# A change to a kernel

A Trainium2 kernel in raw Bass. Each change is traced through the code before it is run; then its result is given, and at the end why.

## The inputs

From the reference program:

~~~python
kernel_name = 'mk_flamingo_gated_d2_seqx_r4_b286a4'
~~~

The reference program's inputs, by name, type and shape:

~~~text
x: float32 [4, 1024, 256]
ctx_1024: float32 [4, 77, 256]
mask_BxS_ff1: float32 [4, 1024]
mask_BxS2_ik0: int32 [4, 77]
g_xattn: float32 [2]
g_ffn: float32 [2]
L0_xattn_Ws: float32 [256, 256]
L0_xattn_W: float32 [256, 256]
L0_xattn_w: float32 [256, 1]
L0_xattn_b: float32 [1, 256]
L0_xattn_Wcw: float32 [1, 256]
L0_xattn_bcw: float32 [1]
L0_xattn_Wcb: float32 [1, 256]
L0_xattn_bcb: float32 [1]
L0_ffn_W: float32 [256, 256]
L0_ffn_b: float32 [256]
L0_ffn_lora_down: float32 [4, 100]
L0_ffn_lora_up: float32 [50, 4]
L0_ffn_down_aux: float32 [100, 256]
L0_ffn_up_aux: float32 [256, 50]
L1_xattn_Wq: float32 [256, 256]
L1_xattn_bq: float32 [256]
L1_xattn_Wk: float32 [256, 256]
L1_xattn_bk: float32 [256]
L1_xattn_Wv: float32 [256, 256]
L1_xattn_bv: float32 [256]
L1_xattn_Wo: float32 [256, 256]
L1_xattn_bo: float32 [256]
L1_ffn_router_w: float32 [16, 256]
L1_ffn_bias: float32 [16]
L1_ffn_gate_w: float32 [16, 256, 256]
L1_ffn_up_w: float32 [16, 256, 256]
L1_ffn_down_w: float32 [16, 256, 256]
L1_ffn_sh_gate_w: float32 [256, 512]
L1_ffn_sh_up_w: float32 [256, 512]
L1_ffn_sh_down_w: float32 [512, 256]
~~~

## The kernel

This version passes the check below. Parts that the changes do not touch are left out, as marked.

~~~python
from contextlib import ExitStack
from dataclasses import dataclass
import numpy as np
import concourse.bass as bass
from concourse import mybir
F32 = mybir.dt.float32
F16 = mybir.dt.float16
I32 = mybir.dt.int32
ALU = mybir.AluOpType
ACT = mybir.ActivationFunctionType
AX = mybir.AxisListType.X
P = 128
D = 256
KC = D // P
B, S, TXT = 4, 1024, 77
TOK = 512
NT = TOK // P
STEPS = B * S // TOK
# ... lines 19 to 27 left out
E, NG, EPG, TOPG, TOPK = 16, 4, 4, 2, 4
EX = E + 2
# ... lines 30 to 32 left out
HRING = 3
SETS = 2 * GRP
SLOTS = 3 * EX
# ... lines 36 to 43 left out
PRELUDE0 = [42, 43, 45, 47, 53]
PHASES = [NORM1, NORM1 + 1, NORM1T, FEAT, COPY]
BUSY = (10, 12, 18, 20, 31, 32, 33, 36, 37, 42, 48)
BUSY1 = (2, 12, 22, 24, 26, 28, 29, 31, 32, 33, 37)
TANH_SLOTS, TANH_SLOTS1 = ([i for i in range(1, SLOTS - 2) if i not in busy][:SETS] for busy in (BUSY, BUSY1))
KV0 = 20
KV_AT = {0: 0, 1: 1, 2: 2, 7: 3}
AHEAD = [b for s, b in KV_AT.items() if b and s < 2 * b + 1]
class Tile:
    def __init__(self, t):
        self.t, self.half = t, t % HALVES
    def at(self, per, k):
        return self.t * per + k
    def batch_at(self, per, k):
        return self.t // HALVES * per + k
    def batch(self):
        return self.t // HALVES
GROUPS = STEPS // 2
CHUNKS = 2 * NT
BLOCKS = 48
NPAIR = BLOCKS // 2
ROWS_G = BLOCKS * P
WORDS = NPAIR
PLACE = 4
XS = 47
SCATTER = 6
# ... lines 70 to 76 stand in the diff
D_LN2T, D_LIN, D_LN3T, D_Q, D_QLO, D_PEAK, D_SC, D_PV, D_OT, D_WO, D_LN4T = 0, 1, 0, 1, 1, 0, 0, 0, 1, 1, 0
P_SC = 1
D_SOFT, A_EXP, D_EXP, A_FILM, D_FILM = 0, 0, 0, 0, 0
D_COPY = 0
ADD_LAG = 9
ROWS_RING = 6
PIECES = 12
COMB_AT = [(6 * SLOTS, 5), (8 * SLOTS, 5), (10 * SLOTS, 5)]
@dataclass
class Unit:
    n: int
    at: int
    routed: bool
    tile: int = 0
    e: int = 0
    f: int = 0
    g: int = 0
    pair: int = 0
    r: int = 0
    entries: tuple = ()
    y_ps: tuple = ()
    y_used: tuple = ()
    bank: int = 0
    stored: int = 0
    late: bool = False
    kept: int = 0
def plan():
    units = []
    nxt = [0] * GROUPS
    def routed(s, u, g):
        p = nxt[g]
        nxt[g] += 1
# ... lines 109 to 124 stand in the diff
    freed = []
    for n, v in enumerate(units):
        v.n = n
        if v.routed:
            v.entries = (entries, entries + 1)
        elif v.f:
            v.entries = (entries,)
        entries += len(v.entries)
        v.bank = len(freed)
        v.late = v.routed and v.at >= LATE
        if v.routed or v.f:
            v.y_ps = (y_ps + 1, y_ps + 2)
            y_ps += 2
        if v.late:
            y_kept += 1
            v.kept = y_kept
            freed.append((True, y_kept))
        elif v.routed:
            y_used += 1
            v.y_used = (y_used,)
            freed.append((False, y_used))
        elif v.f:
            v.y_used = (y_used + 1, y_used + 2)
            y_used += 2
            freed += [(False, y_used - 1), (False, y_used)]
        if v.routed:
            stored[4 * v.late + n % 4] += 16
            v.stored = stored[4 * v.late + n % 4]
    assert nxt == [NPAIR] * GROUPS
    return units, freed
LATE = STEPS * SLOTS
# ... lines 156 to 170 left out
def scatter_slot(n, s):
    return SCATTER + (n // 4 * 3 if s < STEPS else n // 2)
# ... lines 173 to 180 left out
def preludes(i, sc):
    if sc is None or sc.t == STEPS - 1:
# ... lines 183 to 192 left out
def build(nc, a, out):
    ctx = ExitStack()
    with ctx:
# ... lines 196 to 204 left out
        y_dram = [nc.dram_tensor(f"y_rows{n}", [ROWS_G, D], F32, kind="Internal").ap() for n in range(GROUPS)]
        x_part = nc.dram_tensor("x_part", [STEPS, P, NT * D], F32, kind="Internal").ap()
# ... lines 207 to 236 left out
        xT_hi, xT_lo = sb("xT_hi", [P, KC, TOK], F16), sb("xT_lo", [P, KC, TOK], F16)
        eT_hi, eT_lo = sb("eT_hi", [P, KC, TOK], F16), sb("eT_lo", [P, KC, TOK], F16)
# ... lines 239 to 258 left out
        before = sb("before", [P, P], F16)
        ones = sb("ones", [P, P], F16)
        iota = sb("iota", [P, BLOCKS])
        grank = sb("grank", [P, CHUNKS, E])
        gw = sb("gw", [P, CHUNKS, E])
        sel = sb("sel", [P, CHUNKS, E], F16)
        slot_i = sb("slot_i", [P, 3, CHUNKS, TOPK], I32)
        wk = sb("wk", [P, 3, CHUNKS, TOPK])
# ... lines 267 to 300 left out
        pick = xn_flat[:, 0:TOPK * P].rearrange("p (k c e) -> p k c e", k=TOPK, c=CHUNKS)
        pick_w = xn_flat[:, TOPK * P:2 * TOPK * P].rearrange("p (k c e) -> p k c e", k=TOPK, c=CHUNKS)
        p0 = 2 * PAIRS
        over = work[:, p0:p0 + E * 8].rearrange("p (e j) -> p e j", e=E)
        lows = work[:, p0 + 128:p0 + 384].rearrange("p (e f) -> p e f", e=E)
        dest = work[:, p0 + 384:p0 + 512].rearrange("p (c e) -> p c e", c=CHUNKS)
        share, nblk, first, past = (work[:, p0 + 512 + E * n:p0 + 512 + E * (n + 1)] for n in range(4))
        slot_f = work[:, p0 + 576:p0 + 608].rearrange("p (c k) -> p c k", c=CHUNKS)
        owner = work[0:1, p0 + 608:p0 + 608 + BLOCKS]
        K_ahead = xg[:, :, :, :].rearrange("p a b c -> p (a b c)")[:, 0:2 * KC * PAIRS].rearrange("p (a k n) -> p a k n", a=2, k=KC)
        V_ahead = down[:, :, :, :, :].rearrange("p a b c d -> p (a b c d)")[:, 0:2 * PCH * KC * P].rearrange(
            "p (m a k n) -> p m a k n", m=PCH, a=2, k=KC)
        kv_dram = [nc.dram_tensor(f"kv_rows{b}", [P, 2 * KC * (PAIRS + PCH * P)], F16, kind="Internal").ap() for b in AHEAD]
        k_rows = [t[:, 0:2 * KC * PAIRS].rearrange("p (a k n) -> p a k n", a=2, k=KC) for t in kv_dram]
        v_rows = [t[:, 2 * KC * PAIRS:].rearrange("p (m a k n) -> p m a k n", m=PCH, a=2, k=KC) for t in kv_dram]
        rows_ring = [tanh_tiles[:, n // 2, 2 * (n % 2):2 * (n % 2) + 2].rearrange("p a (k d) -> p (a k) d", k=2) for n in range(2 * (HRING - 1))]
        rows_ring += [xscan[:, :, :], feat[:, :, :].rearrange("p c (k d) -> p (c k) d", k=2)]
        y_late = [tanh_tiles[:, HRING - 1, n] for n in range(4)]
        def store_rows(eng, v):
            rows = y_dram[v.g][v.pair * 2 * P:(v.pair + 1) * 2 * P, :].rearrange("(b p) d -> p b d", p=P)
            eng.dma_start(rows, y_rows(v).rearrange("p (b d) -> p b d", b=2)).then_inc(y_stored[4 * v.late + v.n % 4], 16)
        def y_rows(v):
            return y_late[v.n % 4] if v.late else y_out[v.n % 4]
        stage = [tile[:, n, :] for n in range(2)]
        stage += [down[:, n].rearrange("p a b c -> p (a b c)").bitcast(F32) for n in range(4)]
        stage += [xg[:, n].rearrange("p a b -> p (a b)").bitcast(F32) for n in range(2)]
        small_stage = [xs[:, h, 2 * n:2 * n + 2].rearrange("p t d -> p (t d)").bitcast(F32) for h in range(2) for n in range(2)]
        small_stage += [t[:, :, :].rearrange("p k t -> p (k t)").bitcast(F32) for t in (eT_hi, eT_lo)]
        RING = len(stage)
        wq_tmp, wo_tmp = (t[:, :, :].rearrange("p k t -> p (k t)").rearrange("p (h k d) -> p h k d", h=2, k=KC) for t in (qT_hi, qT_lo))
        psF = ctx.enter_context(nc.psum_tensor("psF", [P, 3, 512], F32))
        psE = ctx.enter_context(nc.psum_tensor("psE", [P, 3, 512], F32))
        psY = ctx.enter_context(nc.psum_tensor("psY", [P, 2, 512], F32))
        RHO = 2
        consts = sem("consts")
        x_loaded = [sem("x_loaded0"), sem("x_loaded1")]
        xscan_loaded = sem("xscan_loaded")
        part_stored = [sem("part_stored0"), sem("part_stored1")]
        xc_loaded = [sem("xc_loaded0"), sem("xc_loaded1")]
        xc_stored = [sem("xc_stored0"), sem("xc_stored1")]
        gathered, added, final_stored = sem("gathered"), sem("added"), sem("final_stored")
        rows_got = [sem(f"rows_got{n}") for n in range(ROWS_RING)]
        w_stored, w_lin_loaded, w_scan_loaded = sem("w_stored"), sem("w_lin_loaded"), sem("w_scan_loaded")
        xs_hi, xs_done = sem("xs_hi"), sem("xs_done")
        sel_ready, pos_ps, pos_read = sem("sel_ready"), sem("pos_ps"), sem("pos_read")
        slots_ready, ids_ready, scattered = sem("slots_ready"), sem("ids_ready"), sem("scattered")
        zero_filled = sem("zero_filled")
        xg_loaded = [sem(f"xg_loaded{n}") for n in range(XGRING)]
        y_stored = [sem(f"y_stored{n}") for n in range(8)]
        place_chain, add_chain = sem("place_chain"), sem("add_chain")
        ctx_loaded, text_loaded, wc_loaded, lora_loaded, rows_loaded = (
            sem(n) for n in ("ctx_loaded", "text_loaded", "wc_loaded", "lora_loaded", "rows_loaded"))
        small_loaded = [sem(f"small_loaded{n}") for n in range(6)]
        stage_loaded = [sem(f"stage_loaded{n}") for n in range(RING)]
        split_done = sem("split_done")
        down_stored = [sem(f"down_stored{n}") for n in range(4)]
        setup_pe, setup_dve, setup_act, setup_chain, pool_chain = (
            sem(n) for n in ("setup_pe", "setup_dve", "setup_act", "setup_chain", "pool_chain"))
# ... lines 359 to 364 left out
        xT_ps = sem("xT_ps")
        hi_ready = sem("hi_ready")
        lo_ready = sem("lo_ready")
# ... lines 368 to 408 left out
        def run(prelude, slot):
# ... lines 410 to 412 left out
            for s in range(LAST + 1):
                for i in range(SLOTS):
                    slot(i, s, Tile(s) if s < STEPS else None, Tile(s - 1) if 0 < s <= STEPS else None)
            for i in range(FINAL):
                slot(i, LAST + 1, None, None)
        def place_due(i, s):
            g = (s - 3) // 2
            return g if i == PLACE and s % 2 and 0 <= g < GROUPS else None
        def chunk_due(i, s, lag):
            for g, (start, every) in enumerate(COMB_AT):
                late = s * SLOTS + i - start - lag(g)
                if late >= 0 and late % every == 0 and late // every < CHUNKS:
                    return g, late // every, g * CHUNKS + late // every
            return None
        def gathers_before(n):
            return TOPK * ((n - CHUNKS) // ROWS_RING)
        def buffer(n):
            return (n - CHUNKS) % ROWS_RING
# ... lines 431 to 445 left out
        def _(sp):
# ... lines 447 to 450 left out
            def load_scan(st):
                if st.t:
                    sp.wait_ge(xn_scan, st.at(1, 0))
                if st.t == STEPS - 1:
                    sp.wait_ge(added, CHUNKS)
# ... lines 456 to 508 left out
            def slot(i, s, sc, st):
                T = s * SLOTS + i
                if st and i == 2:
                    if st.t == 0:
                        sp.wait_ge(w_stored, 64)
                    sp.wait_ge(feat_ps, min(s + 1, STEPS))
# ... lines 515 to 521 left out
                if st and i == 26 and s <= STEPS - 2:
# ... lines 523 to 541 left out
                if v and v.routed:
                    if v.r == 0:
                        sp.wait_ge(kv_saved, 48 * len(AHEAD))
                    if v.pair == 0:
                        sp.wait_ge(scattered, 16 * CHUNKS * TOPK * (v.g + 1))
# ... lines 547 to 574 left out
                if sc and 1 <= sc.t < STEPS - 1 and i == (44 if sc.t == STEPS - 2 else 3):
                    load_scan(Tile(s + 1))
                if 2 <= s < STEPS and i == 38:
# ... lines 578 to 580 left out
                if 2 <= s < STEPS and i == 43:
# ... lines 582 to 590 left out
                if due:
                    g, c, n = due
                    sp.wait_ge(added, n + 1)
                    sp.dma_start(ov[2 * g + c // NT][:, c % NT], xc[:, n % 2]).then_inc(xc_stored[n % 2], 16)
            run(None, slot)
            for c in range(CHUNKS):
                sp.wait_ge(added, (GROUPS - 1) * CHUNKS + c + 1)
                sp.dma_start(ov[2 * GROUPS - 2 + c // NT][:, c % NT], x[:, c // NT, c % NT]).then_inc(final_stored, 16)
            for n in range(2):
                sp.wait_ge(xc_stored[n], 16 * ((GROUPS - 1) * CHUNKS // 2))
            sp.wait_ge(final_stored, 16 * CHUNKS)
        @block.gpsimd
        def _(pool):
# ... lines 604 to 639 left out
            def gather(n):
                g, c = n // CHUNKS, n % CHUNKS
                if n >= CHUNKS + ROWS_RING:
                    pool.wait_ge(added, n - ROWS_RING + 1)
                dst = rows_ring[buffer(n)] if g else xscan
                for k in range(TOPK):
                    pool.indirect_dma_start(dst[:, k], None, y_dram[g],
                                            bass.IndirectOffsetOnAxis(ap=slot_i[:, g % 3, c, k:k + 1], axis=0)).then_inc(
                        rows_got[buffer(n)] if g else gathered, 16)
            def keep_pace(i, s):
                if s < STEPS:
                    pool.wait_ge(rho_part, rho_by(s, i - 1))
                elif s <= LAST:
                    pool.wait_ge(up_ps, ups_by(s * SLOTS + i - 3))
            def slot(i, s, sc, st):
                T = s * SLOTS + i
                if 2 <= s < STEPS + 2 and i == 0:
# ... lines 657 to 666 left out
                if st and i == XS:
                    mine = xs[:, st.half]
                    pool.wait_ge(xn_ready, st.at(3, 3))
                    if st.t >= 2:
                        pool.wait_ge(scattered, 16 * CHUNKS * TOPK * (st.t // 2))
# ... lines 672 to 675 left out
                if s % 2 and 0 <= g < GROUPS and i >= SCATTER:
# ... lines 677 to 684 left out
                    mine = [n for n in range(CHUNKS * TOPK) if scatter_slot(n, s) == i]
                    if mine:
                        keep_pace(i, s)
                    for n in mine:
                        c, k = n // TOPK, n % TOPK
# ... lines 690 to 692 left out
                if due:
                    g, c, n = due
                    if c == 0:
# ... lines 696 to 700 left out
                        else:
                            pool.wait_ge(rho_part, STEPS * SETS)
                    if g == 0 and n:
                        pool.wait_ge(added, n)
# ... lines 705 to 720 left out
            for m, count in enumerate(group_stored(GROUPS - 1)):
                pool.wait_ge(y_stored[m], count)
            for c in range(CHUNKS):
                gather((GROUPS - 1) * CHUNKS + c)
        @block.tensor
        def _(pe):
# ... lines 727 to 761 left out
                    for k in range(KC):
                        turn(psE[:, 2, 384 + k * E:384 + (k + 1) * E], rw_rows[0:E, k, :], E)
                    pe.matmul(psF[0:4, 0, 0:D], lora_dT[0:100, :], down_aux[0:100, :], start=True, stop=True).then_inc(setup_pe, 1)
                if part == 3:
                    pe.wait_ge(setup_dve, 4)
                    pe.matmul(psF[0:50, 0, 0:D], lora_uT[0:4, 0:50], lora1[0:4, :], start=True, stop=True).then_inc(setup_pe, 1)
                if part == 4:
                    pe.wait_ge(setup_dve, 5)
                    pe.wait_ge(small_loaded[1], 16)
                    wnat = small_stage[1].rearrange("p (o d) -> p o d", o=2)
                    for k in range(KC):
                        pe.matmul(psY[:, k, 0:D], lora2[0:50, k * P:(k + 1) * P], up_auxT[0:50, :], start=True, stop=False)
                        for o in range(2):
                            last = pe.matmul(psY[:, k, o * P:(o + 1) * P], wnat[:, o, k * P:(k + 1) * P], ident[:, :],
                                             start=False, stop=o == 1)
                    last.then_inc(setup_pe, 1)
            owners = {}
            def routed_product(out_, w_hi, w_lo, e, f, v, b):
                mine = slice(b * P, (b + 1) * P)
                n = v.r % XGRING
                return product(out_, [(w_hi[:, bass.ds(e, 1), k, f * P:(f + 1) * P].rearrange("p o d -> p (o d)"),
                                       w_lo[:, bass.ds(e, 1), k, f * P:(f + 1) * P].rearrange("p o d -> p (o d)"),
                                       xg[:, n, k, mine], xg[:, n, KC + k, mine]) for k in range(KC)])
            def gate_up(v, bank, w_hi, w_lo):
                if v.routed:
                    for b in range(2):
                        for f in range(2):
                            cols = slice((2 * b + f) * P, (2 * b + f + 1) * P)
                            last = routed_product(psE[:, bank, cols], w_hi, w_lo, owners[v.n][b], f, v, b)
                    return last
                return product(psE[:, bank], [(w_hi[:, v.e, k, v.f * P:(v.f + 1) * P], w_lo[:, v.e, k, v.f * P:(v.f + 1) * P],
                                               eT_hi[:, k], eT_lo[:, k]) for k in range(KC)])
            def addresses(v):
                if v.pair == 0:
                    pe.wait_ge(ids_ready, v.g + 1)
                word = pe.value_load(ids[0:1, v.g % 2, v.pair:v.pair + 1])
                owners[v.n] = [pe.snap((word >> (4 * b)) & 15, min_val=0, max_val=E - 1) for b in range(2)]
                for e in owners[v.n]:
                    for c in range(2 * KC):
                        pe.lower_val((e * (KC * D) + c * P) * 2)
            def gate(v):
                if v.n == 0:
                    pe.wait_ge(split_done, len(staged))
                if v.n >= 2:
                    pe.wait_ge(g_done, v.n - 1)
                if v.routed:
                    pe.wait_ge(xg_loaded[v.r % XGRING], 16 * (v.r // XGRING + 1))
                else:
                    pe.wait_ge(lo_ready, Tile(v.tile).at(8, 8))
                gate_up(v, 2 * v.n % 3, gate_hi, gate_lo).then_inc(gate_ps, 1)
            def up(v):
                if v.n >= 1:
                    pe.wait_ge(silu_done, v.n)
                gate_up(v, (2 * v.n + 1) % 3, up_hi, up_lo).then_inc(up_ps, 1)
                owners.pop(v.n, None)
            def down_part(v, b):
                if b == 0:
                    low_wait(pe, v.n)
                bank = v.bank if v.routed else v.bank + b
                if bank >= 2 and (b == 0 or not v.routed):
                    late, count = FREED[bank - 2]
                    if late:
# ... lines 824 to 840 left out
            def positions():
                chosen = sel[:, :, :].rearrange("p c e -> p (c e)")
                width = CHUNKS * E
                pe.matmul(psF[:, 1, 0:width], before[:, :], chosen, start=True, stop=False)
                for c in range(1, CHUNKS):
                    pe.matmul(psF[:, 1, c * E:width], ones[:, :], chosen[:, 0:width - c * E], start=False, stop=c == CHUNKS - 1)
                for c in range(CHUNKS):
                    last = pe.matmul(psF[:, 1, width:width + E], ones[:, :], sel[:, c], start=c == 0, stop=c == CHUNKS - 1)
# ... lines 849 to 862 left out
            def prelude(j, st):
# ... lines 864 to 872 left out
                if j == FEAT:
# ... lines 874 to 878 left out
                    for c in range(KC):
                        last = product(psF[:, c], [(W0h[:, k, c * P:(c + 1) * P], W0l[:, k, c * P:(c + 1) * P],
                                                    xT_hi[:, k], xT_lo[:, k]) for k in range(KC)])
# ... lines 882 to 893 left out
            def slot(i, s, sc, st):
                T = s * SLOTS + i
# ... lines 896 to 947 left out
                if i == SOFT:
                    pe.wait_ge(rhoT_ready, st.at(1, 1))
                    if st.t < STEPS - 1:
# ... lines 951 to 956 left out
                if i == LN2T:
# ... lines 958 to 962 left out
                    transpose_x(xT_ps)
                if i == LIN:
                    pe.wait_ge(lo_ready, st.at(8, 2))
                    if st.t:
                        pe.wait_ge(w_lin_loaded, 16 * 2 * st.t)
                    for t in range(NT):
                        last = product(psF[:, t // 2, t % 2 * D:t % 2 * D + D],
                                       [(xT_hi[:, k, t * P:(t + 1) * P], xT_lo[:, k, t * P:(t + 1) * P],
# ... lines 971 to 973 left out
                if i == LN3T:
                    pe.wait_ge(xn_ready, st.at(3, 2))
                    transpose_x(xT_ps)
                if i == QPROJ:
                    pe.wait_ge(lo_ready, st.at(8, 4))
                    pe.wait_ge(w_scan_loaded, 16 * min(2 * st.t + 1, 2 * STEPS - 2))
                    for c in range(KC):
                        product(psF[:, c], [(Wqh[:, k, c * P:(c + 1) * P], Wql[:, k, c * P:(c + 1) * P],
                                             xT_hi[:, k], xT_lo[:, k]) for k in range(KC)]).then_inc(q_ps, 1)
# ... lines 983 to 1019 left out
                    c = PV.index(i)
                    pe.wait_ge(p_lo_ready, st.at(2 * PCH, PCH * (c + 1)))
                    for t in range(NT):
                        cut, col = slice(t * P, (t + 1) * P), t % 2 * (P + HC)
                        for k in range(PCH):
                            rows = ROWS[k]
                            pe.matmul(psF[:, t // 2, col:col + P + HC], p_hi[0:rows, k, cut], V_hi[0:rows, k, c],
                                      start=k == 0, stop=False)
                            pe.matmul(psF[:, t // 2, col:col + P], p_hi[0:rows, k, cut], V_lo[0:rows, k, c],
                                      start=False, stop=False)
                            last = pe.matmul(psF[:, t // 2, col:col + P + HC], p_lo[0:rows, k, cut], V_hi[0:rows, k, c],
                                             start=False, stop=k == PCH - 1)
                    last.then_inc(pv_ps, 1)
                if i == OT:
                    pe.wait_ge(o_ready, st.at(2, 2))
                    transpose_x(xT_ps)
                if i == WO:
                    pe.wait_ge(lo_ready, st.at(8, 6))
                    pe.wait_ge(w_lin_loaded, 16 * (2 * st.t + 1))
                    for t in range(NT):
                        last = product(psF[:, t // 2, t % 2 * D:t % 2 * D + D],
                                       [(xT_hi[:, k, t * P:(t + 1) * P], xT_lo[:, k, t * P:(t + 1) * P],
                                         Woh[:, k, :], Wol[:, k, :]) for k in range(KC)])
                        if t % 2:
                            last.then_inc(wo_ps, 1)
                if i == LN4T:
                    pe.wait_ge(xn_ready, st.at(3, 3))
                    transpose_x(xT_ps)
                if i == ROUTE:
                    pe.wait_ge(lo_ready, st.at(8, 8))
                    for t in range(NT):
                        last = product(psF[:, 0, t * E:(t + 1) * E],
                                       [(eT_hi[:, k, t * P:(t + 1) * P], eT_lo[:, k, t * P:(t + 1) * P],
                                         RWh[:, k, :], RWl[:, k, :]) for k in range(KC)])
                    last.then_inc(logit_ps, 1)
            run(prelude, slot)
        @block.scalar
        def _(act):
            def high_half(dst, ready, per, n, st, done, last=0):
                if on_dve(last, st):
                    return
                for c in range(KC):
                    act.wait_ge(ready, st.at(per, 2 * n + c + 1))
                    act.copy(dst[:, c], psF[:, c]).then_inc(done, 1)
            def prelude(j, st):
                if j == NORM1T:
                    high_half(xT_hi, xT_scan, 2, 0, st, hi_scan, last=2)
            def scan(i, st):
                for s in range(SETS):
                    if i == tanh_slots(st)[s]:
                        g, c = s // 2, s % 2
                        if s == 0:
                            act.wait_ge(feat_ready, st.at(1, 1))
                        if s == 6 and st.t == 0:
                            act.wait_ge(rows_loaded, 128)
                            act.activation(gains[:, :], gains[:, :], ACT.Tanh).then_inc(setup_act, 1)
                        js = range(min(4, TXT - 4 * g))
                        n = st.at(SETS, s)
                        if n >= HRING:
                            act.wait_ge(rho_part, n - HRING + 1)
                        for j in js:
                            col = st.batch() * TXT + 4 * g + j
                            act.activation(tanh_tiles[:, n % HRING, j], feat[:, c], ACT.Tanh,
                                           bias=text_bias[:, c, col:col + 1]).then_inc(h_ready, 1)
            def slot(i, s, sc, st):
                T = s * SLOTS + i
# ... lines 1086 to 1113 left out
                if v and v.late:
                    if v.kept == 1:
                        act.wait_ge(rho_part, STEPS * SETS)
# ... lines 1117 to 1125 left out
                if i == SOFT + 1 + A_EXP:
                    act.wait_ge(sm_sub, st.at(1, 1))
                    act.activation(sm[:, 2], sm[:, 1], ACT.Exp).then_inc(sm_exp, 1)
                if i == FILM + A_FILM:
                    act.wait_ge(film_in, st.at(1, 1))
                    for n in range(2):
                        last = act.activation(film[:, n], film[:, n], ACT.Tanh, bias=bc_row[:, n:n + 1])
                    last.then_inc(film_ready, 1)
                if i == LN2T + A_LN2T:
                    high_half(xT_hi, xT_ps, 8, 0, st, hi_ready)
                if i == LN3T + A_LN3T:
                    high_half(xT_hi, xT_ps, 8, 1, st, hi_ready)
                if i == QPROJ + A_Q and not on_dve(0, st):
                    for c in range(KC):
                        act.wait_ge(q32_ready, st.at(2, c + 1))
                        act.copy(qT_hi[:, c], xn_t[:, c]).then_inc(q_hi, 1)
                if i == PEAKT + A_PEAKT:
                    act.wait_ge(peakT_ps, st.at(1, 1))
                    act.mul(peakT[0:32, :], psF[0:32, 0], -1.0).then_inc(peakT_ready, 1)
                for m in range(2 * PCH):
                    if i == SCORE_SLOTS[m] + A_SC:
                        k, rows = m % PCH, ROWS[m % PCH]
                        act.wait_ge(sc_ps, st.at(2 * PCH, m + 1))
                        if m >= 2:
                            act.wait_ge(p_lo_ready, st.at(2 * PCH, m - 1))
                        act.activation(p32[0:rows, m % 2], psF[0:rows, k % 2], ACT.Exp).then_inc(p_ready, 1)
                if i == OT + A_OT:
                    high_half(xT_hi, xT_ps, 8, 2, st, hi_ready)
                if i == LN4T + A_LN4T:
                    if st.t:
                        act.wait_ge(up_ps, OF_S[st.t - 1, EX - 1, 1].n + 1)
                    high_half(eT_hi, xT_ps, 8, 3, st, hi_ready)
                if i == ROUTE:
                    act.wait_ge(logit_ps, st.at(1, 1))
                    act.activation(rs[:, 0], psF[:, 0, 0:NT * E].rearrange("p (t e) -> p t e", t=NT), ACT.Tanh,
                                   scale=0.5).then_inc(score_ready, 1)
            run(prelude, slot)
        @block.vector
        def _(dve):
            su = Chain(dve, setup_chain)
            fr = Chain(dve, front_chain)
            rc = Chain(dve, route_chain)
            sn = Chain(dve, scan_chain)
            kv = Chain(dve, kv_chain)
            pl = Chain(dve, place_chain)
            ad = Chain(dve, add_chain)
            def split(ch, hi, lo, src):
                ch.link(dve.tensor_copy(hi, src))
                return dve.tensor_tensor(lo, src, hi, ALU.subtract)
            su.link(dve.memset(coef_w[:, :, :], 0.0))
            su.link(dve.memset(coef_b[:, :, :], 0.0))
            su.link(dve.memset(text_mask[:, :, :], -3e38))
            def by_slot(dst, src, op):
                whole = TXT // 4
                d = dst.rearrange("p (j i) -> p i j", j=4)
                op(d[:, 0:whole, :], src[:, 0:4 * whole].rearrange("p (i j) -> p i j", j=4))
                su.link(op(d[:, whole, 0:TXT - 4 * whole], src[:, 4 * whole:TXT]))
            def setup(part):
                if part == 0:
                    dve.wait_ge(setup_pe, 1)
                    dve.tensor_copy(ctxT, psE[:, 0:KC, 0:B * TXT]).then_inc(setup_dve, 1)
# ... lines 1187 to 1268 left out
            def low_half(hi, lo, ready, per, n, st, done, turned=xT_ps, last=0):
                for c in range(KC):
                    if on_dve(last, st):
                        dve.wait_ge(turned, st.at(per, 2 * n + c + 1))
                        dve.tensor_copy(hi[:, c], psF[:, c]).then_inc(ready, 1)
                    dve.wait_ge(ready, st.at(per, 2 * n + c + 1))
                    dve.tensor_tensor(lo[:, c], psF[:, c], hi[:, c], ALU.subtract).then_inc(done, 1)
# ... lines 1276 to 1321 left out
            def choose(st):
# ... lines 1323 to 1325 left out
                dve.tensor_scalar(sel[:, mine], grank[:, mine], float(TOPK), None, ALU.is_lt).then_inc(sel_ready, 1)
                rc.link(dve.tensor_scalar(rs[:, 8], grank[:, mine], float(TOPK), None, ALU.is_lt))
# ... lines 1328 to 1334 left out
            def place(g):
                n = g % 2
                cols = CHUNKS * E
# ... lines 1338 to 1346 left out
                dve.scalar_tensor_tensor(out=dest, in0=first.unsqueeze(1).to_broadcast([P, CHUNKS, E]), scalar=float(P),
                                         in1=psF[:, 1, 0:cols].rearrange("p (c e) -> p c e", c=CHUNKS),
# ... lines 1349 to 1358 left out
                if g >= 3:
                    dve.wait_ge(added, CHUNKS * (g - 2))
                two = owner.rearrange("p (w b) -> p w b", b=2)
                dve.scalar_tensor_tensor(out=ids[0:1, n], in0=two[:, :, 1], scalar=float(E), in1=two[:, :, 0],
                                         op0=ALU.mult, op1=ALU.add).then_inc(ids_ready, 1)
                dve.wait_ge(pos_read, g + 1)
                for k in range(TOPK):
                    dve.scalar_tensor_tensor(out=pick[:, k], in0=grank[:, :, :], scalar=float(k), in1=dest,
                                             op0=ALU.is_equal, op1=ALU.mult)
                    last = dve.scalar_tensor_tensor(out=pick_w[:, k], in0=grank[:, :, :], scalar=float(k), in1=gw[:, :, :],
                                                    op0=ALU.is_equal, op1=ALU.mult)
                pl.link(last)
                pl.link(dve.tensor_reduce(slot_f.rearrange("p c k -> p k c"), pick, AX, ALU.add))
                dve.tensor_copy(slot_i[:, g % 3], slot_f).then_inc(slots_ready, 1)
                pl.link(dve.tensor_reduce(wk[:, g % 3].rearrange("p c k -> p k c"), pick_w, AX, ALU.add))
            def add_shared(v, b):
                dve.wait_ge(y_ps, v.y_ps[b])
                if v.e > E:
                    dve.wait_ge(y_used, OF_S[v.tile, E, 1].y_used[b])
                xt = x[:, v.tile % 2, 2 * b:2 * b + 2].rearrange("p t d -> p (t d)")
                dve.scalar_tensor_tensor(out=xt, in0=psY[:, (v.bank + b) % 2], scalar=sh_scale[:, 0:1], in1=xt,
                                         op0=ALU.mult, op1=ALU.add).then_inc(y_used, 1)
            def keep_rows(v):
                dve.wait_ge(y_ps, v.y_ps[1])
                dve.tensor_copy(y_out[v.n % 4], psY[:, v.bank % 2]).then_inc(y_used, 1)
            def add_rows(dst, rows, g, c):
                for k in range(TOPK):
                    last = dve.scalar_tensor_tensor(out=dst, in0=rows[:, k], scalar=wk[:, g % 3, c, k:k + 1], in1=dst,
                                                    op0=ALU.mult, op1=ALU.add)
# ... lines 1388 to 1393 stand in the diff
                    moments(sn, xscan, scan_norm[:, st.half])
                if j == NORM1 + 1:
                    if st.t >= 2:
                        dve.wait_ge(xs_done, st.t - 1)
                    if st.t == 0:
                        setup(0)
                    normalise(sn, xscan, scan_norm[:, st.half], xn_scan)
                    if st.t == 0:
                        setup(6)
                if j == NORM1T:
                    low_half(xT_hi, xT_lo, hi_scan, 2, 0, st, lo_scan, turned=xT_scan, last=2)
                    if st.t == 0:
                        setup(1)
                if j == COPY:
                    if st.t:
                        dve.wait_ge(h_ready, st.at(2 * TXT, 0))
                    dve.wait_ge(feat_ps, st.at(1, 1))
                    dve.tensor_copy(feat[:, :, :], psF[:, 0:KC]).then_inc(feat_ready, 1)
            def scan(i, st):
                if st.t == 0:
                    if i in (0, 3, 6, 10):
                        setup((0, 3, 6, 10).index(i) + 2)
                    for n in range(len(staged) * i // (SLOTS - 3), min(len(staged) * (i + 1) // (SLOTS - 3), len(staged))):
                        split_expert(n)
            def slot(i, s, sc, st):
                T = s * SLOTS + i
                v = began(T, ADD)
                if v and not v.routed and v.f:
                    add_shared(v, 0)
                v = began(T, KEEP)
                if v and v.routed and not v.late:
                    keep_rows(v)
                elif v and v.f:
                    add_shared(v, 1)
                v = began(T, LOW)
                if v and v.n >= FIRST_LATE:
                    n = v.n % 4
                    dve.wait_ge(ghi_done, v.n + 1)
                    dve.tensor_tensor(hid_lo[:, n], tile[:, v.n % 2], hid_hi[:, n], ALU.subtract).then_inc(glo_late, 1)
                v = began(T, PROD)
                if v:
                    n = v.n % 2
                    dve.wait_ge(silu_done, v.n + 1)
                    dve.wait_ge(up_ps, v.n + 1)
                    dve.tensor_tensor(tile[:, n], tile[:, n], psE[:, (2 * v.n + 1) % 3], ALU.mult).then_inc(g_done, 1)
                if st and i == 0:
                    dve.wait_ge(rho_part, st.at(SETS, SETS))
                    dve.tensor_copy(rhoT, psF[:, RHO]).then_inc(rhoT_ready, 1)
                if 2 <= s < STEPS + 2 and i == CHOOSE:
# ... lines 1443 to 1448 stand in the diff
                due = chunk_due(i, s, add_lag)
                if due:
                    g, c, n = due
                    dve.wait_ge(xc_loaded[n % 2], 16 * (n // 2 + 1))
                    if g:
                        dve.wait_ge(rows_got[buffer(n)], 16 * (gathers_before(n) + TOPK))
                    else:
                        dve.wait_ge(gathered, 16 * TOPK * (n + 1))
                    add_rows(xc[:, n % 2], rows_ring[buffer(n)] if g else xscan, g, c).then_inc(added, 1)
                if sc:
                    scan(i, sc)
                for phase, nx in preludes(i, sc):
                    prelude(phase, nx)
                kst, k0 = kv_stage(i, s)
                if kst and k0 == -2:
                    t0 = kst.batch() * TXT
                    for dst, src in ((ctx8_hi, ctxT_hi), (ctx8_lo, ctxT_lo)):
                        for k2 in range(KC):
                            s = src[:, k2, bass.ds(t0, TXT)].unsqueeze(1).to_broadcast([P, HC, TXT])
                            last = dve.tensor_copy(dst[:, k2], s)
                    last.then_inc(ctx8_ready, 1)
                if kst and 0 <= k0 < KVN:
                    for n in range(2 * k0, min(2 * (k0 + 1), 9)):
                        lo, hi, tmp = kv_parts(kst, n)
                        dve.wait_ge(kv_ps, kst.batch_at(9, n + 1))
                        if n == 0 and kst.batch() in AHEAD[1:]:
# ... lines 1475 to 1548 left out
                if i == LN2T + D_LN2T:
                    low_half(xT_hi, xT_lo, hi_ready, 8, 0, st, lo_ready)
                    fr.link(dve.tensor_tensor(xt, xt, b1_row[:, :].unsqueeze(1).to_broadcast([P, NT, D]), ALU.add))
                if i == LN3T + D_LN3T:
                    low_half(xT_hi, xT_lo, hi_ready, 8, 1, st, lo_ready)
# ... lines 1554 to 1562 left out
                            dve.tensor_copy(qT_hi[:, c], xn_t[:, c]).then_inc(q_hi, 1)
                        dve.wait_ge(q_hi, st.at(2, c + 1))
                        dve.tensor_tensor(qT_lo[:, c], xn_t[:, c], qT_hi[:, c], ALU.subtract).then_inc(q_lo, 1)
                for u in range(8):
                    if i == PEAK_SLOTS[u] + D_PEAK:
                        dve.wait_ge(peak_ps, st.at(8, u + 1))
                        dve.tensor_reduce(peak[:, u // 2, HC * (u % 2):HC * (u % 2 + 1)].rearrange("p (b h) -> p b h", b=2),
                                          psF[:, 0:2, 0:PH].rearrange("p b (h t) -> p b h t", t=TXT), AX,
                                          ALU.max).then_inc(peak_used, 1)
                if i == PEAKT:
                    fr.link(dve.tensor_tensor(xt, xt, bo_row[:, :].unsqueeze(1).to_broadcast([P, NT, D]), ALU.add))
                for m in range(2 * PCH):
                    if i == SCORE_SLOTS[m] + D_SC:
                        k, rows = m % PCH, ROWS[m % PCH]
                        dve.wait_ge(p_ready, st.at(2 * PCH, m + 1))
                        dve.tensor_copy(p_hi[0:rows, k], p32[0:rows, m % 2]).then_inc(p_hi_ready, 1)
                if i - D_PV in PV:
                    c = PV.index(i - D_PV)
                    dve.wait_ge(pv_ps, st.at(2, c + 1))
                    pv = psF[:, 0:2, 0:2 * (P + HC)].rearrange("p b (t n) -> p b t n", t=2)
                    iv = inv[:, c].rearrange("p (b t) h -> p b t h", b=2)
                    fr.link(dve.reciprocal(iv, pv[:, :, :, P:P + HC]))
                    for t in range(NT):
                        last = dve.tensor_tensor(xn_o[:, c, t], pv[:, t // 2, t % 2, 0:P].rearrange("p (h d) -> p h d", h=HC),
                                                 inv[:, c, t].unsqueeze(2).to_broadcast([P, HC, DH]), ALU.mult)
                    last.then_inc(o_ready, 1)
                if i == OT + D_OT:
                    low_half(xT_hi, xT_lo, hi_ready, 8, 2, st, lo_ready)
                if i == LN4T + D_LN4T:
                    low_half(eT_hi, eT_lo, hi_ready, 8, 3, st, lo_ready)
# ... lines 1593 to 1602 stand in the diff
          "L0_ffn_down_aux", "L0_ffn_up_aux", "L1_xattn_Wq", "L1_xattn_bq", "L1_xattn_Wk", "L1_xattn_bk",
          "L1_xattn_Wv", "L1_xattn_bv", "L1_xattn_Wo", "L1_xattn_bo", "L1_ffn_router_w", "L1_ffn_bias",
          "L1_ffn_gate_w", "L1_ffn_up_w", "L1_ffn_down_w", "L1_ffn_sh_gate_w", "L1_ffn_sh_up_w",
          "L1_ffn_sh_down_w"]
def kernel(**inputs):
    import concourse.bacc as bacc
    from concourse.bass_utils import run_bass_kernel_spmd
    nc = bacc.Bacc("TRN2", target_bir_lowering=False, num_devices=1, dynamic_dma_scratch_size=4096)
    arrays, args = {}, {}
    for name in INPUTS:
        v = np.ascontiguousarray(inputs[name])
        arrays[f"in_{name}"] = v
        args[name] = nc.dram_tensor(f"in_{name}", v.shape, mybir.dt.from_np(v.dtype), kind="ExternalInput").ap()
    out = nc.dram_tensor("out_x", (B, S, D), F32, kind="ExternalOutput").ap()
    build(nc, args, out)
    r = run_bass_kernel_spmd(nc, [arrays], core_ids=[0])
    return r.results[0]["out_x"]
~~~

## The check

Each version is built for the chip and then run in the instruction-level simulator with its race detector on. The run must end, and the outputs must be finite and agree with the reference within bounds. A version can fail by a data race, a semaphore race, a deadlock, NaN or inf, wrong values, a read of memory that it has not written, or a refusal by the build. The simulator fills memory that was never written with NaN and refuses most reads of bytes that still belong to an earlier tile.

## Change 1, to the kernel above

~~~diff
--- before.py
+++ after.py
@@ -70,7 +70,10 @@
 XGRING = 3
 COMB = 5
 LAST = STEPS + 2
-FINAL = 12
+LAST_SHARED = 18
+HELD = 2 * NT
+FINAL = 3 * (LAST_SHARED + HELD) + 12 - SLOTS
+LAST_ADD = 3 * (LAST_SHARED + HELD // 2) + 11 - SLOTS
 SILU, PROD, HIGH, LOW, DOWN, ADD, KEEP, STORE = 1, 2, 3, 5, 8, 9, 10, 11
 BEHIND = 2
 A_LN2T, A_LN3T, A_OT, A_LN4T, A_Q, A_PEAKT, A_SC = 0, 0, 0, 0, 1, 0, 0
@@ -109,16 +112,19 @@
         units.append(Unit(len(units), s * SLOTS + 3 * u, True, g=g, pair=p, r=g * NPAIR + p))
     for s in range(2, LAST + 1):
         for u in range(6, 10):
-            if s - 2 < STEPS:
+            if s - 2 < STEPS - 2:
                 j = u - 6
                 units.append(Unit(len(units), s * SLOTS + 3 * u, False, tile=s - 2, e=E + j // 2, f=j % 2))
         for u in range(18 if s > STEPS else 16):
-            if 6 <= u < 10 and s < LAST:
+            if 6 <= u < 10 and s < STEPS or 8 <= u < 12 and STEPS <= s < LAST:
                 continue
             behind, now = (s - 5) // 2, (s - 3) // 2
             g = now if s % 2 == 0 or u >= 12 else behind
             if 0 <= g < GROUPS and nxt[g] < NPAIR and s >= 2 * g + 3:
                 routed(s, u, g)
+    for n in range(HELD):
+        j = n % NT
+        units.append(Unit(len(units), LAST * SLOTS + 3 * (LAST_SHARED + n), False, tile=STEPS - 2 + n // NT, e=E + j // 2, f=j % 2))
     units.sort(key=lambda v: v.at)
     entries = y_ps = y_used = y_kept = bank = 0
     stored = [0] * 8
@@ -1388,6 +1394,10 @@
                     if k < TOPK - 1:
                         ad.link(last)
                 return last
+            def add_last(c):
+                n = (GROUPS - 1) * CHUNKS + c
+                dve.wait_ge(rows_got[buffer(n)], 16 * (gathers_before(n) + TOPK))
+                add_rows(x[:, c // NT, c % NT], rows_ring[buffer(n)], GROUPS - 1, c).then_inc(added, 1)
             def prelude(j, st):
                 if j == NORM1:
                     dve.wait_ge(xscan_loaded, st.at(16, 16))
@@ -1443,6 +1453,8 @@
                     ex = Tile(s - 2)
                     dve.wait_ge(ranked, ex.at(1, 1))
                     choose(ex)
+                if s > LAST and i >= LAST_ADD and i % 3 == 0 and (i - LAST_ADD) // 3 < NT:
+                    add_last((i - LAST_ADD) // 3)
                 g = place_due(i, s)
                 if g is not None:
                     place(g)
@@ -1593,10 +1605,8 @@
                 if i in ROUTE_SLOTS:
                     route(ROUTE_SLOTS.index(i), st)
             run(prelude, slot)
-            for c in range(CHUNKS):
-                n = (GROUPS - 1) * CHUNKS + c
-                dve.wait_ge(rows_got[buffer(n)], 16 * (gathers_before(n) + TOPK))
-                add_rows(x[:, c // NT, c % NT], rows_ring[buffer(n)], GROUPS - 1, c).then_inc(added, 1)
+            for c in range(NT, CHUNKS):
+                add_last(c)
 INPUTS = ["x", "ctx_1024", "mask_BxS2_ik0", "g_xattn", "g_ffn",
           "L0_xattn_Ws", "L0_xattn_W", "L0_xattn_w", "L0_xattn_b", "L0_xattn_Wcw", "L0_xattn_bcw",
           "L0_xattn_Wcb", "L0_xattn_bcb", "L0_ffn_W", "L0_ffn_b", "L0_ffn_lora_down", "L0_ffn_lora_up",
~~~

### Trace

1. The diff, in order.
   - Constants: `LAST_SHARED` 18, `HELD` 8, a longer `FINAL`, a new `LAST_ADD`.
   - `plan()`: in-step shared units stop at tile 5. The routed skip becomes u 8..11 for s = 8 and 9. Eight shared units for tiles 6 and 7 go after the routed ones. They read `eT_hi`/`eT_lo`, write psE and psY, and count in `up_ps`, `silu_done`, `g_done`, `y_ps`, `y_used`.
   - New `add_last(c)`: waits `rows_got`, updates `x`, increments `added`.
   - DVE slot: calls `add_last` for c = 0..3 when s > LAST.
   - DVE tail: keeps c = 4..7 only.

2. Constants. B·S/TOK gives STEPS = 8. NT = 4, GROUPS = 4, CHUNKS = 8, NPAIR = 24, EX = 18, SLOTS = 54, LAST = 10. New FINAL = 3·26 + 12 − 54 = 36. LAST_ADD = 3·22 + 11 − 54 = 23. Held unit n starts at 540 + 54 + 3n = 594 + 3n, which is slot i = 3n of s = 11. The last is i = 21, with its KEEP at 31 and STORE at 32, so 36 final slots hold every stage.

3. Does `assert nxt == [NPAIR] * GROUPS` still hold?
   - Group 0: s=3 gives 4 units, s=4 gives 12, s=5 gives 8 behind, total 24.
   - Group 1: 4, 12, 8 from s = 5, 6, 7, total 24.
   - Group 2: s=7 gives 4. s=8 has u 0..7 and 12..15, so 12. s=9 has u 0..7 behind, so 8. Total 24.
   - Group 3: s=9 has u 12..17, so 6, and s=10 gives 18. Total 24.

   The plan is accepted. There are 96 routed and 32 shared units, n = 0..127. The held units sort last, as n = 120..127.

4. `add_last` trips: i ≥ 23, i % 3 == 0 and (i − 23)//3 < 4 give i = 24, 27, 30, 33 for c = 0, 1, 2, 3. These touch `x[:, 0, c]`, which is tile 6. Is the read of `x` ordered after the tile 6 shared adds on the same engine? The Trainium skill's VectorE page warns that program order does not make a same-engine read-after-write safe. Tile 6's second f=1 unit (n = 123) adds at i = 18 and 19. At i = 24 `add_shared` for n = 125, b = 0, waits `y_ps`. That product came after `down_part` consulted `FREED[bank - 2]`, which is the n = 123 b = 0 add. The b = 1 half follows at i = 25, ahead of c = 2 at i = 30. The exact wait sits in left-out lines after `late, count = FREED[bank - 2]`, but the bank indices fit.

5. Tail c = 4..7 reads `x[:, 1]`, written by n = 127 at i = 30 and 31. Between them stands `add_last(3)` at i = 33, with three `ad.link(last)` calls on later VectorE instructions. The skill states that VectorE's queue is strict FIFO, and `pl.link(last)` in `place` covers earlier instructions the same way. No fault is established here.

6. Gather ring: n = 30 waits `added` ≥ 25 and n = 31 waits ≥ 26. Those come from `add_last(0)` and `add_last(1)`, which need only gathers 24 and 25, which wait on `added` ≥ 19 and 20. No cycle lies here. The SP waits at the tail, `(GROUPS - 1) * CHUNKS + c + 1`, match increments 25..32 in the same order.

7. Operands of the held units. `gate_up` for a shared unit reads `eT_hi[:, k], eT_lo[:, k]`, and the buffers are declared `sb("eT_hi", [P, KC, TOK], F16), sb("eT_lo", [P, KC, TOK], F16)`: one tile's worth, no ring. Does anything write them between tile 6's normalisation and i = 0 of s = 11? `run` passes `Tile(s - 1)` as `st` for 0 < s ≤ 8, so tile 6's LN4T is at s = 7 and tile 7's LN4T at s = 8. Tile 7 therefore wants the same bytes three steps before the held tile 6 units read them.

8. What guards that overwrite? On the scalar queue:
   `if st.t: act.wait_ge(up_ps, OF_S[st.t - 1, EX - 1, 1].n + 1)`.
   - First trip, st.t = 1 at s = 2: it names tile 0, e = 17, f = 1, at s = 2, u = 9, slot 27. This is unchanged.
   - Middle trip, st.t = 6 at s = 7: it names tile 5, planned at s = 7, slot 27. This is unchanged.
   - Last trip, st.t = 7 at s = 8: it names tile 6, e = 17, f = 1. Before the change that unit was at s = 8, slot 27. Now it is held unit j = 3, n = 123, at 594 + 9 = 603. The wait becomes `up_ps` ≥ 124.

   The diff leaves this line and the single `eT` pair alone.

9. Can `up_ps` reach 124 while ScalarE stands at s = 8? `up(v)` on TensorE does `if v.n >= 1: pe.wait_ge(silu_done, v.n)`. Unit 123 needs `silu_done` ≥ 123, hence SILU of every unit up to 122. The SILU lines are left out. Even so, the same queue's slot s = 8 precedes its later program: units of s = 9 and s = 10 begin at T ≥ 486, and their SILU stage is at start + 1, after LN4T of s = 8 (T at most 485).

   If SILU belongs to ScalarE, TensorE stops within a few units. If it did not, ScalarE still holds `if v and v.late: ...` with the `y_kept` drain of psY, whose KEEP stage for those units is also after the blocked wait, and `down_part` waits on `FREED[bank - 2]`. Either way TensorE cannot get to unit 123.

10. Does another path release it? Besides the `up_ps` increments, ScalarE's own `high_half(eT_hi, xT_ps, 8, 3, ...)` for tile 7 follows the wait. So `hi_ready`, then VectorE's `lo_ready` for LN4T and TensorE's ROUTE wait `lo_ready, st.at(8, 8)` at s = 8, stay unmet. TensorE issues ROUTE of s = 8 long before s = 11. This is a second and fully printed cycle: ScalarE waits `up_ps` ≥ 124, TensorE waits `lo_ready` ≥ 64, VectorE waits `hi_ready` (whichever engine does the copy, `on_dve` does not remove the ScalarE wait), and nothing advances. `hi_ready` is raised on ScalarE after its wait when `on_dve(0, st)` is false. If VectorE did the copy instead, the keep and SILU chain of step 9 would still close the cycle.

11. Weighing. Plan counts, added-chunk order and ring waits close. The certain event is at s = 8: the guard on the single `eT` buffers now names a unit three steps later, whose own progress depends on the blocked queue. No schedule avoids it, and wrong values cannot be reached before it. The forecast is a hang found by the simulator.

Verdict before the run: it deadlocks (chance of passing: 4 in 100).

### Result

The version deadlocked.

~~~text
DeadlockException: Deadlock detected!
simulate(): machine quiescent with 54 timeline(s) still parked — deadlock:
  core 0 I-1976: parked on SemWait { wait: SyncWait { sync_type: semaphore, id: 221, ant_name: Some("up_ps"), wait_mode: sem_ge_imm, wait_value: Some(89), wait_reg: None }, receive_overhead_ns: 0 }
  core 0 I-20492: parked on SemWait { wait: SyncWait { sync_type: semaphore, id: 187, ant_name: Some("lo_ready"), wait_mode: sem_ge_imm, wait_value: Some(64), wait_reg: None }, receive_overhead_ns: 29 }
~~~

## Trying a fix

Steps 8 to 10 found it: held unit 123 turns ScalarE's guard into `up_ps` >= 124. The message's `lo_ready` 64 is TensorE's tile 7 ROUTE wait; `up_ps` 89 means unit 88, the first of s = 9, behind that ROUTE. Tile 7 needs operand storage separate from held tile 6.

~~~diff
--- before.py
+++ after.py
@@ -243,4 +243,6 @@
         xT_hi, xT_lo = sb("xT_hi", [P, KC, TOK], F16), sb("xT_lo", [P, KC, TOK], F16)
         eT_hi, eT_lo = sb("eT_hi", [P, KC, TOK], F16), sb("eT_lo", [P, KC, TOK], F16)
+        def ffn_T(t):
+            return (xT_hi, xT_lo) if t == STEPS - 1 else (eT_hi, eT_lo)
         stats, norm = sb("stats", [P, NT, 6]), sb("norm", [P, 2, NT])
         veps, dif, nwt = sb("veps", [P, NT]), sb("dif", [P, NT]), sb("nwt", [P, NT])
@@ -797,5 +799,5 @@
                     return last
                 return product(psE[:, bank], [(w_hi[:, v.e, k, v.f * P:(v.f + 1) * P], w_lo[:, v.e, k, v.f * P:(v.f + 1) * P],
-                                               eT_hi[:, k], eT_lo[:, k]) for k in range(KC)])
+                                               ffn_T(v.tile)[0][:, k], ffn_T(v.tile)[1][:, k]) for k in range(KC)])
             def addresses(v):
                 if v.pair == 0:
@@ -1056,5 +1058,5 @@
                     for t in range(NT):
                         last = product(psF[:, 0, t * E:(t + 1) * E],
-                                       [(eT_hi[:, k, t * P:(t + 1) * P], eT_lo[:, k, t * P:(t + 1) * P],
+                                       [(ffn_T(st.t)[0][:, k, t * P:(t + 1) * P], ffn_T(st.t)[1][:, k, t * P:(t + 1) * P],
                                          RWh[:, k, :], RWl[:, k, :]) for k in range(KC)])
                     last.then_inc(logit_ps, 1)
@@ -1159,7 +1161,7 @@
                     high_half(xT_hi, xT_ps, 8, 2, st, hi_ready)
                 if i == LN4T + A_LN4T:
-                    if st.t:
+                    if 0 < st.t < STEPS - 1:
                         act.wait_ge(up_ps, OF_S[st.t - 1, EX - 1, 1].n + 1)
-                    high_half(eT_hi, xT_ps, 8, 3, st, hi_ready)
+                    high_half(ffn_T(st.t)[0], xT_ps, 8, 3, st, hi_ready)
                 if i == ROUTE:
                     act.wait_ge(logit_ps, st.at(1, 1))
@@ -1602,5 +1604,5 @@
                     low_half(xT_hi, xT_lo, hi_ready, 8, 2, st, lo_ready)
                 if i == LN4T + D_LN4T:
-                    low_half(eT_hi, eT_lo, hi_ready, 8, 3, st, lo_ready)
+                    low_half(*ffn_T(st.t), hi_ready, 8, 3, st, lo_ready)
                 if i in ROUTE_SLOTS:
                     route(ROUTE_SLOTS.index(i), st)
~~~

Tile 7's LN4T goes to `xT_hi`/`xT_lo`, whose last WO read precedes the LN4T transpose; no next tile needs them. Tile 6 keeps `eT_hi`/`eT_lo`, so the unit 123 wait is unnecessary and the cycle opens. All writers and readers switch together, without more SBUF. Left-out aliases of either pair, or a tail race around `add_last` that the deadlock hid, are the remaining risks. The printed order favours a pass. Chance of passing: 82 in 100.

The patched version passed the check.

The run confirms that the deadlock is gone and the outputs agree; no chip ran the patched version. The patch cures the fault: tile 6 keeps `eT`, tile 7's printed writers and readers use `xT`, and the held units and `add_last` stay. It gives up `xT` as free storage after tile 7's WO. The forecast's remark on left-out aliases is a guess, though none showed in the run. No hunk was tested alone.

## Why change 1 failed

The rule is that a wait may not depend on work that itself lies behind the wait. Before the change, the guard for tile 7 named a unit at s = 8, slot 27, ahead of tile 7's LN4T, so the single `eT_hi`/`eT_lo` pair was free in time. The cycle would hang a chip too (not run); the Trainium skill's hang page lists unsatisfiable semaphore waits.

The trace in hindsight. The forecast of a deadlock was right. Step 8 decided it by evaluating the guard at its last trip, and step 10 found the ROUTE wait that the message prints. Step 10's "fully printed" says too much: its cycle runs through VectorE's wait on `hi_ready` only if `on_dve(0, st)` is false, and `on_dve` is left out. Step 9 rested on left-out SILU lines and a guess about their engine, and step 4 on left-out waits in `down_part`; the pass of the patched version shows no fault in the order that step 4 argued for. Step 5 leans on the strict FIFO queue, which alone does not make a same-engine read-after-write safe, as step 4 had noted; the order it needs would come from the `ad.link` waits, and the code of `Chain` is left out. The message prints two of the 54 parked timelines, and ScalarE's wait for 124 is not one of them. The trace did not predict the printed `up_ps` wait for 89, but that wait fits the cause: 76 units start by the end of s = 7 and 12 more in s = 8, which makes unit 88 the first of s = 9. Which engine holds that wait is not settled by the printed lines.

To carry over. When a change moves units to a later step, evaluate each guard at every trip where it names one of them, and check that the awaited increment does not depend, through any engine's program, on work behind that wait.
